# A change to a kernel

A Trainium2 kernel in raw Bass. Each change is traced through the code before it is run; then its result is given, and at the end why.

## The inputs

From the reference program:

~~~python
kernel_name = 'mk_vit_tower_postln_d4_tok_img1024_r4_c03c64'
~~~

The reference program's inputs, by name, type and shape:

~~~text
x: float32 [32, 3, 128, 128]
L0_tok_W: float32 [256, 768]
L0_tok_b: float32 [256]
L0_attn_qkv_w: float32 [768, 256]
L0_attn_q_norm_w: float32 [16]
L0_attn_q_norm_b: float32 [16]
L0_attn_k_norm_w: float32 [16]
L0_attn_k_norm_b: float32 [16]
L0_attn_proj_w: float32 [256, 256]
L0_attn_proj_b: float32 [256]
L0_ffn_norm_scale: float32 [256]
L0_ffn_w_router: float32 [8, 256]
L0_ffn_w_up: float32 [8, 1408, 256]
L0_ffn_w_down: float32 [8, 256, 704]
L1_attn_Wq: float32 [256, 256]
L1_attn_Wk: float32 [256, 256]
L1_attn_Wv: float32 [256, 256]
L1_attn_Wo: float32 [256, 256]
L1_attn_Wbet: float32 [256, 16]
L1_attn_Wf: float32 [256, 16]
L1_attn_norm_w: float32 [256]
L1_ffn_W_r: float32 [256, 256]
L1_ffn_W_k: float32 [256, 256]
L1_ffn_W_v: float32 [256, 256]
L1_ffn_mu_r: float32 [256]
L1_ffn_mu_k: float32 [256]
L2_attn_w_qkv: float32 [768, 256]
L2_attn_w_out: float32 [256, 256]
L2_ffn_controller: float32 [256, 16, 4]
L2_ffn_f1: float32 [256, 16, 4, 64]
L2_ffn_f2: float32 [16, 4, 64, 256]
L2_ffn_bias: float32 [16, 4, 64]
L3_attn_W: float32 [256, 256]
L3_attn_b: float32 [256]
L3_ffn_weight_int8: int8 [256, 256]
L3_ffn_weight_scale: float32 [256, 1]
L3_ffn_bias: float32 [256]
~~~

## The kernel

This version passes the check below. Parts that the changes do not touch are left out, as marked.

~~~python
from contextlib import ExitStack
import concourse.bass as bass
from concourse import mybir
ALU = mybir.AluOpType
ACT = mybir.ActivationFunctionType
AX = mybir.AxisListType
F32 = mybir.dt.float32
BF16 = mybir.dt.bfloat16
I32 = mybir.dt.int32
U32 = mybir.dt.uint32
I8 = mybir.dt.int8
P = 128
D = 256
DC = D // P
IMAGES = 32
TOK = 64
T = IMAGES * TOK // P
PAIR = 2
TURNS = T // PAIR
HEADS = 16
HD = D // HEADS
SLOT = 32
HC = HEADS * SLOT // P
HR = P // SLOT
PATCH = 768
PC = PATCH // P
E = 8
HID = 704
# ... lines 29 to 34 stand in the diff
GPT = P // GROUP
CG = 4
MAGIC = 12582912.0
class Tally:
    def __init__(self, eng, sem, turn=0, per=0):
        self.eng, self.sem, self.base, self.n = eng, sem, turn * per, 0
# ... lines 41 to 43 left out
    def settle(self):
        self.eng.wait_ge(self.sem, self.base + self.n)
def starts_free(eng, sem, n):
    eng.sem_inc(sem, n)
def bcast(ap, axis, n):
    ap = ap.unsqueeze(axis)
# ... lines 50 to 65 left out
def transposes(pe, out, src, ident, chunks):
    for c in range(chunks):
        ins = pe.transpose(out[:, c, :], src[:, c * P:(c + 1) * P], ident)
    return ins
def attention_pe(pe, sem, turn, p, s, B, ident, ident_bf, mask, maskT, stage):
# ... lines 71 to 76 left out
    if stage in ("scores_a", "scores_b", "shifted_a", "shifted_b"):
# ... lines 78 to 84 left out
        rows = HD if first else HD + 1
# ... lines 86 to 115 left out
def attention_act(act, sem, turn, p, s, B, stage, scale):
    v = turn * PAIR + p + 1
    if stage == "copies":
        act.wait_ge(sem("kT_made"), v)
        act.copy(s["kT"].rearrange("p c n -> p (c n)"), B[3]).then_inc(sem("kT_copied"), 1)
        act.wait_ge(sem("qT_made"), v)
        act.copy(s["qT"].rearrange("p c n -> p (c n)"), B[2]).then_inc(sem("qT_copied"), 1)
    if stage == "again":
        act.wait_ge(sem("qmT_made"), v)
        act.copy(s["qT"].rearrange("p c n -> p (c n)"), B[0]).then_inc(sem("qmT_copied"), 1)
# ... lines 126 to 133 left out
    if stage == "oT":
        act.wait_ge(sem("oT_made"), v)
        act.copy(s["oT"], B[0]).then_inc(sem("oT_copied"), 1)
    if stage == "of":
        act.wait_ge(sem("of_made"), v)
        act.copy(s["of"].rearrange("p c n -> p (c n)"), B[2][:, 0:D]).then_inc(sem("of_copied"), 1)
# ... lines 140 to 160 left out
def score_matmuls(pe, S, QT, KT, masks=None):
# ... lines 162 to 164 left out
    for hf in range(DC):
        for r in range(HR):
            rows = slice(SLOT * r, SLOT * (r + 1))
            for i in range(2):
                at = slice(i * TOK, (i + 1) * TOK)
                ins = pe.matmul(S[at, r, hf * KEYS:(hf + 1) * KEYS], QT[rows, hf, at],
                                KT[rows, hf, i, :, :].rearrange("p e k -> p (e k)"),
# ... lines 172 to 175 left out
        ins = pe.transpose(out[:, c * P:(c + 1) * P], probs[:, c * P:(c + 1) * P], ident)
    return ins
def weigh_values(pe, out, PT, VB):
    for c in range(CHUNKS):
        for i in range(2):
            at = slice(i * TOK, (i + 1) * TOK)
            ins = pe.matmul(out[at, c * 2 * VW:(c + 1) * 2 * VW], PT[:, c, at],
                            VB[:, i, c, :, :].rearrange("p e x -> p (e x)"), start=True, stop=True,
# ... lines 184 to 193 stand in the diff
def scores_view(S):
    return S[:, :, 0:2 * KEYS].rearrange("p r (x k) -> p r x k", k=TOK)
# ... lines 196 to 201 left out
def vit_tower(nc, io, out):
    ctx = ExitStack()
    with ctx:
        def sb(name, shape, dt=F32, where=ctx):
            return where.enter_context(nc.sbuf_tensor(name, shape, dt))
        def dram(name, shape, dt=F32):
            return nc.dram_tensor(name, shape, dt).ap()
        banks = ctx.enter_context(nc.psum_tensor("banks", [P, 8, 512], F32))
        B = [[banks[:, 4 * p + k, :] for k in range(4)] for p in range(PAIR)]
        H = sb("H", [P, T, D])
        ident = sb("ident", [P, P])
        ident_bf = sb("ident_bf", [P, P], BF16)
        minus_half = sb("minus_half", [P, 2 * HEADS])
        loaded = ctx.enter_context(nc.semaphore("constants_loaded"))
        slot_rows = dram("slot_rows", (SLOTS * P, D))
        expert_rows = dram("expert_rows", (SLOTS * P, D))
        io["out"] = out
        with nc.Block() as block:
            @block.sync
            def _(sp):
                sp.dma_start(ident[:, :], io["ident"]).then_inc(loaded, 16)
# ... lines 223 to 225 left out
            def _(dve):
                dve.memset(minus_half[:, :], -0.5)
        scores_all = sb("scores_all", [P, T, E])
        with ExitStack() as normed:
            xn_all = normed.enter_context(nc.sbuf_tensor("xn_all", [P, T, D], F32))
            embed_and_first_attention(nc, io, banks, H, ident, minus_half, scores_all, xn_all, slot_rows)
            first_experts(nc, io, banks, H, ident, minus_half, scores_all, xn_all, slot_rows, expert_rows)
        vit_rest(nc, io, B, banks, H, ident, ident_bf, minus_half)
def rsqrt_pool(pool, sem_in, value, ap, half, sem_out):
    pool.wait_ge(sem_in, value)
    pool.tensor_tensor(ap, ap, half, ALU.pow).then_inc(sem_out, 1)
def attention_buffers(nc, ctx, tag):
    def sb(name, shape):
        return ctx.enter_context(nc.sbuf_tensor(f"{name}_{tag}", shape, F32))
# ... lines 240 to 266 left out
def embed_and_first_attention(nc, io, banks, H, ident, minus_half, scores_all, xn_all, slot_rows):
    with ExitStack() as ctx:
        def sb(name, shape, dt=F32):
            return ctx.enter_context(nc.sbuf_tensor(name, shape, dt))
        sem = Sems(nc, ctx, "a")
# ... lines 272 to 285 left out
        w_mean = sb("w_mean", [P, DC, 2 * HEADS])
        patches = [sb(f"patches{p}", [P, PC, P]) for p in range(SLOTS_IN)]
# ... lines 288 to 294 stand in the diff
        VB = [sb(f"VB{p}", [P, 2, CHUNKS, 2, VW]) for p in range(2)]
        neg = sb("neg", [P, HEADS])
        probs = sb("probs", [P, HEADS * TOK])
        PT = sb("PT", [P, CHUNKS, P])
        den = sb("den", [P, HEADS])
# ... lines 300 to 308 left out
        S = banks[:, 0:4, :]
# ... lines 310 to 328 left out
        def ticks(steps):
            for tick in range(T + 3):
                for lag, step in steps:
                    if 0 <= tick - lag < T:
                        step(tick - lag)
        with nc.Block() as block:
            @block.sync
            def _(sp):
                def load(t):
                    sp.dma_start(patches[t % SLOTS_IN][:, :, :], io["patches"][t, :, :, :]
                                 ).then_inc(sem(f"patches{t % SLOTS_IN}"), 16)
# ... lines 340 to 348 left out
                for t in range(SLOTS_IN, T):
                    sp.wait_ge(sem("embedded"), t - SLOTS_IN + 1)
                    load(t)
            @block.gpsimd
            def _(pool):
                pool.memset(zeros[:, :], 0.0).then_inc(sem("zeroed"), 1)
                pool.wait_ge(sem("zeroed"), 1)
                for k in range(SLOTS // 4):
                    pool.dma_start(slot_rows[k * 4 * P:(k + 1) * 4 * P, :].rearrange("(p r) d -> p (r d)", r=4),
                                   zeros[:, :]).then_inc(sem("slots_cleared"), 16)
                pool.wait_ge(sem("third_weights"), 16 * len(third))
                def residual(t):
                    pool.wait_ge(sem("h_made"), t + 1)
                    if t >= 3:
                        pool.wait_ge(sem("added"), t - 2)
                    pool.tensor_tensor(xb[t % 3][:, :], H[:, t, :], b_proj[:, :], ALU.add).then_inc(sem("biased"), 1)
# ... lines 365 to 379 stand in the diff
                def embed(t):
                    pe.wait_ge(sem(f"patches{t % SLOTS_IN}"), 16 * (t // SLOTS_IN) + 16)
# ... lines 382 to 390 left out
                def turn_h(t):
                    pe.wait_ge(sem("h_made"), t + 1)
                    transposes(pe, halves(HTB), H[:, t, :], ident[:, :], DC).then_inc(sem("hT_made"), 1)
# ... lines 394 to 402 left out
                def queries_keys(t):
# ... lines 404 to 406 left out
                    if t:
                        pe.wait_ge(sem("qk_scaled"), t)
# ... lines 409 to 411 left out
                def values(t):
# ... lines 413 to 416 left out
                    value_matmuls(pe, V, hT, w_qkv[:, :, 2 * D:3 * D]).then_inc(sem("v_made"), 1)
# ... lines 418 to 423 left out
                def turn_qk(t):
                    pe.wait_ge(sem("qk_scaled"), t + 1)
# ... lines 426 to 451 left out
            def _(act):
                def copy_oT(t):
                    act.wait_ge(sem("oT_made"), t + 1)
                    act.copy(oT[:, :, :], halves(OT)).then_inc(sem("oT_copied"), 1)
                def copy_hT(t):
                    act.wait_ge(sem("hT_made"), t + 1)
                    if t:
                        act.wait_ge(sem("v_made"), t)
                    act.copy(hT[:, :, :], halves(HTB)).then_inc(sem("hT_copied"), 1)
                def squares(t):
                    act.wait_ge(sem("qk_made"), t + 1)
                    if t:
                        act.wait_ge(sem("head_sum"), t)
                    act.square(sq[:, :], QK).then_inc(sem("squared"), 1)
# ... lines 466 to 471 stand in the diff
                        act.wait_ge(sem("VB_cleared"), 1)
                    else:
                        act.wait_ge(sem("o_made"), t - 1)
                    for e in range(2):
                        at = slice(e * TOK, (e + 1) * TOK)
                        ins = act.copy(VB[t % 2][at, :, :, e, 0:HD],
                                       V[at, :].rearrange("p (i c x) -> p i c x", i=2, x=HD))
                    ins.then_inc(sem("v_copied"), 1)
                def copy_xnT(t):
                    act.wait_ge(sem("xnT_made"), t + 1)
                    act.copy(xnT[:, :, :], halves(XNT)).then_inc(sem("xnT_copied"), 1)
                def copy_PT(t):
                    act.wait_ge(sem("PT_made"), t + 1)
                    act.copy(PT[:, 0:4, :].rearrange("p c n -> p (c n)"), PTB[:, 0:4 * P]).then_inc(sem("PT_low"), 1)
                def copy_qk(t):
                    act.wait_ge(sem("qkT_made"), t + 1)
                    act.activation(QT[:, :, :], halves(QKT[:, 0:D]), ACT.Identity, bias=head_w[:, 1:2],
                                   scale=head_w[:, 0:1]).then_inc(sem("qT_copied"), 1)
                    for e in range(2):
                        ins = act.activation(KT[:, :, :, e, :].rearrange("p c i k -> p (c i) k"),
                                             QKT[:, D:2 * D].rearrange("p (c k) -> p c k", k=TOK), ACT.Identity,
                                             bias=k_cols[:, 1, e:e + 1], scale=k_cols[:, 0, e:e + 1])
                    ins.then_inc(sem("kT_copied"), 1)
                def rms(t):
                    act.wait_ge(sem("ln_done"), t + 1)
# ... lines 497 to 504 stand in the diff
                def embedded(t):
                    dve.wait_ge(sem("embedded"), t + 1)
                    dve.tensor_tensor(H[:, t, :], X, b_tok[:, :], ALU.add).then_inc(sem("h_made"), 1)
# ... lines 508 to 517 left out
                def shift(t):
# ... lines 519 to 523 left out
                        dve.wait_ge(sem("PT_made"), t)
                    dve.tensor_tensor(by_head_key(probs[:, :]), scores_view(S), bcast(by_head(neg[:, :]), 3, TOK),
# ... lines 526 to 539 stand in the diff
                    dve.tensor_tensor(per_head(qk[:, :]), per_head(QK), bcast(rstd[:, :], 2, HD), ALU.mult
                                      ).then_inc(sem("qk_scaled"), 1)
# ... lines 542 to 555 left out
                                      ).then_inc(sem("o_divided"), 1)
                def scaled(t):
# ... lines 558 to 563 stand in the diff
                for i, b in enumerate(VB):
                    for e in range(2):
                        ins = dve.memset(b[e * TOK:(e + 1) * TOK, :, :, e, HD], 1.0)
                ins.then_inc(sem("VB_cleared"), 1)
# ... lines 568 to 585 left out
                dve.tensor_copy(scores_all[:, :, :].rearrange("p t e -> p (t e)"), ROUTED).then_inc(sem("scores_kept"), 1)
                dve.wait_ge(sem("scores_kept"), 1)
def layer_norm(dve, sem, turn, tally, s, eps, dst, name="ln"):
# ... lines 589 to 601 left out
def first_experts(nc, io, banks, H, ident, minus_half, scores_all, xn_all, slot_rows, expert_rows):
    with ExitStack() as ctx:
# ... lines 604 to 619 stand in the diff
        top = sb("top", [P, T, 8])
        which = sb("which", [P, T, 8], U32)
        which_f = sb("which_f", [P, T, 2])
        ramp = sb("ramp", [P, E])
        before = sb("before", [P, P])
# ... lines 625 to 627 left out
        full = sb("full", [P, T])
        tile_no = sb("tile_no", [P, SLOTS])
        hot = sb("hot", [P, 2, T, E])
        both = sb("both", [P, T, E])
# ... lines 632 to 642 left out
        past = sb("past", [P, SLOTS, E])
        tile_f = sb("tile_f", [P, SLOTS])
        constants = [(ramp, "ramp"), (before, "before"), (ones, "ones"), (keep, "keep"), (keep_e, "keep_e"),
                     (full, "full"), (tile_no, "tile_no")]
        rank_bank, total_bank = banks[:, 0, 0:T * E], banks[:, 1, 0:T * E]
        with nc.Block() as block:
            @block.sync
# ... lines 650 to 664 stand in the diff
                act.activation(gate[:, 1, :], gate[:, 1, :], ACT.Exp).then_inc(sem("tops_exp"), 1)
            @block.tensor
# ... lines 667 to 673 left out
            def _(dve):
                tally = Tally(dve, sem("dve_route"))
                for t in range(T):
                    tally.mark(dve.max(top[:, t, :], scores_all[:, t, :]))
# ... lines 678 to 734 left out
                tally.mark(dve.tensor_copy(slot[:, :, :], slot_f[:, :, :]))
                tally.settle()
def deal_rows(nc, sem, xn, slot_rows, slot):
    with nc.Block() as block:
        @block.gpsimd
        def _(pool):
            for t in range(T):
                for k in range(2):
                    pool.indirect_dma_start(
# ... lines 744 to 866 stand in the diff
            return ctx.enter_context(nc.sbuf_tensor(name, shape, dt))
        got = [[sb(f"got{p}{k}", [P, D]) for k in range(2)] for p in range(PAIR)]
# ... lines 869 to 871 left out
        with nc.Block() as block:
            @block.gpsimd
            def _(pool):
                for t in range(T):
# ... lines 876 to 878 left out
                    for k in range(2):
                        pool.indirect_dma_start(
                            out=got[p][k][:, :], out_offset=None, in_=expert_rows,
                            in_offset=bass.IndirectOffsetOnAxis(ap=slot[:, k, t:t + 1].bitcast(U32), axis=0)
                        ).then_inc(sem(f"got{p}{k}"), 16)
                    if p == 1 and t >= 3:
                        for q in tiles:
                            rsqrt_pool(pool, sem("ln_var"), t - 3 + q + 1, s[q]["agg"][:, 1:2], minus_half[:, 0:1],
                                       sem("ln_rstd"))
                for q in tiles:
                    rsqrt_pool(pool, sem("ln_var"), T - 1 + q, s[q]["agg"][:, 1:2], minus_half[:, 0:1],
                               sem("ln_rstd"))
# ... lines 891 to 923 left out
def delta_projections(nc, io, banks, H, ident, chains, rates):
    with ExitStack() as ctx:
        def sb(name, shape, dt=F32):
            return ctx.enter_context(nc.sbuf_tensor(name, shape, dt))
        sem = Sems(nc, ctx, "p")
# ... lines 929 to 938 left out
        with nc.Block() as block:
            @block.sync
            def _(sp):
                sp.dma_start(w[:, :, :], io["delta_w"]).then_inc(sem("weights"), 16)
                sp.dma_start(w_rate[:, :, :], io["rate_w"]).then_inc(sem("weights"), 16)
                for m in range(6):
                    starts_free(sp, sem(f"stored{m}"), 128)
                starts_free(sp, sem("rate_stored"), 32)
                with sp.Fori(0, CG) as g:
                    for m in range(6):
                        sp.wait_ge(sem(f"made{m}"), g + 2)
                        half = m % 2
                        for b in range(IMAGES // CG):
                            dst = outs[m // 2][bass.ds(g, 1), half * 8:half * 8 + 8, :, b, :].rearrange(
                                "g h d t -> (g h d) t")
                            sp.dma_start(dst, made[m][:, b * TOK:(b + 1) * TOK]).then_inc(sem(f"stored{m}"), 16)
# ... lines 955 to 959 left out
                for m in range(6):
                    sp.wait_ge(sem(f"stored{m}"), (CG + 1) * 128)
# ... lines 962 to 985 left out
            def _(act):
# ... lines 987 to 989 left out
                with act.Fori(0, CG) as g:
                    act.wait_ge(sem("xT_made"), g + 2)
                    act.copy(xT[:, :, :], banks[:, 0:2, :]).then_inc(sem("xT_copied"), 1)
# ... lines 993 to 997 left out
                    for m in range(4, 6):
                        act.wait_ge(sem("qkv_made"), g * 6 + m + 1)
                        act.wait_ge(sem(f"stored{m}"), g * 128 + 128)
                        act.copy(made[m][:, :], banks[:, 2 + m, :]).then_inc(sem(f"made{m}"), 1)
                    act.wait_ge(sem("rate_logits"), g + 1)
                    act.wait_ge(sem("rate_stored"), g * 32 + 32)
                    act.activation(rate[:, :], banks[0:2 * HEADS, 0, :], ACT.Sigmoid).then_inc(sem("rate_made"), 1)
            @block.vector
            def _(dve):
                for m in range(4):
                    starts_free(dve, sem(f"made{m}"), 1)
                with dve.Fori(0, CG) as g:
                    dve.wait_ge(sem("xT_made"), g + 1)
                    dve.tensor_scalar(x[:, :, :], H[:, bass.ds(g * NT, NT), :], 1.0, None, ALU.mult).then_inc(sem("x_copied"), 1)
                    for m in range(4):
                        dve.wait_ge(sem("sigmoid"), g * 4 + m + 1)
                        dve.wait_ge(sem(f"stored{m}"), g * 128 + 128)
# ... lines 1015 to 1032 left out
def delta_rule(nc, banks, ident, chains, rates):
    with ExitStack() as ctx:
        def sb(name, shape, dt=F32):
            return ctx.enter_context(nc.sbuf_tensor(name, shape, dt))
        sem = Sems(nc, ctx, "d")
# ... lines 1038 to 1046 left out
        S = [state(0), state(2)]
# ... lines 1048 to 1060 left out
        with nc.Block() as block:
# ... lines 1062 to 1072 left out
                             ).then_inc(sem("stored"), 16)
                sp.wait_ge(sem("stored"), 16)
                sp.wait_ge(sem("loaded_v"), 16)
            @block.scalar
            def _(act):
# ... lines 1078 to 1084 left out
                for t in range(TOK):
                    act.wait_ge(sem("prod_made"), t + 1)
                    for g in range(CG):
                        ins = act.activation(faded[:, g, :, :].rearrange("p v k -> p (v k)"),
                                             S[t % 2][:, g, :, :].rearrange("p v k -> p (v k)"), ACT.Copy,
                                             scale=rate[:, g, 1, t:t + 1])
# ... lines 1091 to 1166 left out
def middle_layers(nc, io, banks, H, ident, ident_bf, minus_half, o_chains, perm_t, sel):
    with ExitStack() as ctx:
        def sb(name, shape, dt=F32):
            return ctx.enter_context(nc.sbuf_tensor(name, shape, dt))
        sem = Sems(nc, ctx, "b")
# ... lines 1172 to 1192 left out
        gate = sb("gate_b", [P, D])
# ... lines 1194 to 1210 left out
        S = banks[:, 0:4, :]
# ... lines 1212 to 1233 left out
        def ticks(steps):
            for tick in range(T + 5):
                for lag, step in steps:
                    if 0 <= tick - lag < T:
                        step(tick - lag)
        with nc.Block() as block:
            @block.sync
            def _(sp):
                def load(t):
                    for i in range(2):
                        sp.dma_start(oTc[t % SLOTS_IN][:, :, i * TOK:(i + 1) * TOK],
                                     images[t * 2 + i, :, :, :].rearrange("c f t -> f c t")
                                     ).then_inc(sem(f"o_in{t % SLOTS_IN}"), 16)
# ... lines 1247 to 1256 left out
            def _(pool):
# ... lines 1258 to 1270 left out
                def rstd(n):
                    def step(t):
                        pool.wait_ge(sem(f"ln{n}_var"), t + 1)
                        pool.tensor_tensor(agg[n][:, 1:2], agg[n][:, 1:2], minus_half[:, 0:1], ALU.pow
                                           ).then_inc(sem(f"ln{n}_rstd"), 1)
# ... lines 1276 to 1278 left out
            def _(pe):
# ... lines 1280 to 1326 left out
                def select(t):
# ... lines 1328 to 1332 left out
                    for c in range(DC):
                        for k in range(2):
                            rows = slice(k * TOK, (k + 1) * TOK)
# ... lines 1336 to 1385 left out
            def _(act):
# ... lines 1387 to 1409 left out
                def exponent(t):
                    act.wait_ge(sem("shifted"), t + 1)
                    act.activation(probs[:, :], probs[:, :], ACT.Exp, scale=HD ** -0.5).then_inc(sem("probs"), 1)
                def store_selected(t):
                    act.wait_ge(sem("selected"), t + 1)
                    for k in range(2):
                        at = t * GPT + 4 * k
# ... lines 1417 to 1424 left out
                def copy_qk(t):
# ... lines 1426 to 1429 left out
                    for e in range(2):
                        ins = act.activation(KT[:, :, :, e, :].rearrange("p c i k -> p (c i) k"),
                                             QKT[:, D:2 * D].rearrange("p (c k) -> p c k", k=TOK), ACT.Copy,
                                             scale=parity[:, e:e + 1])
                    ins.then_inc(sem("qkT_copied"), 1)
                def copy_oT(t):
# ... lines 1436 to 1439 left out
                def copy_v(t):
# ... lines 1441 to 1443 left out
                    for e in range(2):
                        at = slice(e * TOK, (e + 1) * TOK)
# ... lines 1446 to 1559 left out
def mixed_experts(nc, io, banks, sel, inter):
    QUAD = 4
    with ExitStack() as ctx:
        def sb(name, shape, dt=F32):
            return ctx.enter_context(nc.sbuf_tensor(name, shape, dt))
        sem = Sems(nc, ctx, "x")
        f1 = [sb(f"f1_{p}", [P, DC, FE]) for p in range(QUAD)]
        f2 = [sb(f"f2_{p}", [FE, D]) for p in range(QUAD)]
        bias = sb("bias_x", [FE, ME])
        inner = [sb(f"inner{p}", [FE, T * GPT]) for p in range(QUAD)]
        res = [sb(f"res_x{p}", [P, D]) for p in range(QUAD)]
        tiles = range(QUAD)
        with nc.Block() as block:
# ... lines 1573 to 1601 left out
            def _(act):
                act.wait_ge(sem("bias"), 16)
# ... lines 1604 to 1606 left out
                with act.Fori(0, ME // QUAD) as turn:
                    for p in tiles:
                        act.wait_ge(sem(f"hidden{p}"), turn + 1)
                        act.activation(inner[p][:, :], banks[0:FE, 2 * p, 0:P], ACT.Relu,
                                       bias=bias[:, bass.ds(turn * QUAD + p, 1)]).then_inc(sem(f"inner{p}"), 1)
# ... lines 1612 to 1626 left out
def mix_back_and_scan(nc, io, B, H, ident, minus_half, inter, perm_t, biggest):
    with ExitStack() as ctx:
        def sb(name, shape, dt=F32):
            return ctx.enter_context(nc.sbuf_tensor(name, shape, dt))
        sem = Sems(nc, ctx, "e")
# ... lines 1632 to 1645 left out
        with nc.Block() as block:
# ... lines 1647 to 1657 left out
            def _(pool):
                with pool.Fori(0, TURNS) as turn:
                    for name in ("ln1", "ln2"):
                        for p in tiles:
                            rsqrt_pool(pool, sem(name + "_var"), turn * 2 + p + 1, s[p]["agg"][:, 1:2],
                                       minus_half[:, 0:1], sem(name + "_rstd"))
# ... lines 1664 to 1691 left out
            def _(act):
                act.wait_ge(sem("weights"), 16 * len(weights))
                with act.Fori(0, TURNS) as turn:
# ... lines 1695 to 1698 left out
                    for p in tiles:
                        act.wait_ge(sem("lam_logits"), turn * 2 + p + 1)
                        for m in range(DC):
                            ins = act.activation(lam[p][:, m, :], B[p][2][:, m * P:(m + 1) * P], ACT.Sigmoid,
                                                 bias=b_lam[:, m:m + 1])
# ... lines 1704 to 1750 left out
def int8_layer(nc, io, B, H, ident_bf, minus_half, biggest):
    with ExitStack() as ctx:
        def sb(name, shape, dt=F32):
            return ctx.enter_context(nc.sbuf_tensor(name, shape, dt))
        sem = Sems(nc, ctx, "q")
# ... lines 1756 to 1758 left out
        bias = sb("bias_q", [P, D])
        top = sb("top_q", [P, 1])
        scale = sb("scale_q", [P, 1])
# ... lines 1762 to 1765 left out
        res = [sb(f"res_q{p}", [P, D]) for p in range(PAIR)]
# ... lines 1767 to 1771 left out
        with nc.Block() as block:
# ... lines 1773 to 1786 left out
            def _(pool):
                pool.wait_ge(sem("row_max"), 1)
                pool.partition_all_reduce(scale[:, :], top[:, :], P, bass.bass_isa.ReduceOp.max).then_inc(sem("max"), 1)
                with pool.Fori(0, TURNS) as turn:
                    for p in tiles:
                        rsqrt_pool(pool, sem("ln_var"), turn * 2 + p + 1, s[p]["agg"][:, 1:2], minus_half[:, 0:1],
                                   sem("ln_rstd"))
# ... lines 1794 to 1808 left out
            def _(act):
                act.wait_ge(sem("weights"), 16 * len(weights))
                act.copy(w[:, :, :], w8[:, :, :].bitcast(I8)).then_inc(sem("w_ready"), 1)
                with act.Fori(0, TURNS) as turn:
                    for p in tiles:
                        act.wait_ge(sem("qT_made"), turn * 2 + p + 1)
                        act.copy(qT[p][:, :, :].rearrange("p c n -> p (c n)"), TB[p]).then_inc(sem("qT_copied"), 1)
            @block.vector
            def _(dve):
# ... lines 1818 to 1825 left out
                with dve.Fori(0, TURNS) as turn:
# ... lines 1827 to 1837 left out
                    for p in tiles:
                        dve.wait_ge(sem("sums"), turn * 2 + p + 1)
                        tally.mark(dve.scalar_tensor_tensor(out=s[p]["r"], in0=B[p][1][:, 0:D], scalar=scale[:, 0:1],
                                                            in1=w_scale[:, :], op0=ALU.mult, op1=ALU.mult))
                    tally.settle()
                    for p in tiles:
                        tally.mark(dve.tensor_tensor(s[p]["r"], s[p]["r"], bias[:, :], ALU.add))
                    tally.settle()
                    for p in tiles:
                        tally.mark(dve.tensor_tensor(s[p]["r"], s[p]["r"], H[:, bass.ds(turn * 2 + p, 1), :]
# ... lines 1848 to 1851 left out
                    layer_norm(dve, sem, turn, tally, s, 1e-5, [res[p][:, :] for p in tiles])
                    dve.wait_ge(sem("ln_done"), turn * 2 + 2)
                    assert tally.n == PER_Q, tally.n
# ... lines 1855 to 1861 stand in the diff
        return np.broadcast_to(np.asarray(v, np.float32)[None, :], (P, len(v)))
    def columns(v):
        return v.reshape(DC, P).T
    order = [8 * hf + 2 * r + e for e in range(2) for r in range(HR) for hf in range(DC)]
    by_parity = np.concatenate([np.arange(HD) + HD * h for h in order])
    order = [8 * hf + 2 * r + e for r in range(HR) for hf in range(DC) for e in range(2)]
    by_chunk = np.concatenate([np.arange(HD) + HD * h for h in order])
    qkv = a("L0_attn_qkv_w").T
    qkv = np.concatenate([qkv[:, 0:2 * D], qkv[:, 2 * D:][:, by_parity]], 1)
# ... lines 1871 to 1874 left out
    control = a("L2_ffn_controller").reshape(D, ME)
# ... lines 1876 to 1920 left out
def laid_out(inputs):
    import numpy as np
    def a(name):
        return np.asarray(inputs[name])
    def rows(w):
# ... lines 1926 to 1959 left out
    io = {n: nc.dram_tensor("in_" + n, a.shape, mybir.dt.from_np(a.dtype), kind="ExternalInput").ap()
          for n, a in arrays.items()}
# ... lines 1962 to 1965 left out
~~~

## The check

Each version is built for the chip and then run in the instruction-level simulator with its race detector on. The run must end, and the outputs must be finite and agree with the reference within bounds. A version can fail by a data race, a semaphore race, a deadlock, NaN or inf, wrong values, a read of memory that it has not written, or a refusal by the build. The simulator fills memory that was never written with NaN and refuses most reads of bytes that still belong to an earlier tile.

## Change 1, to the kernel above

~~~diff
--- before.py
+++ after.py
@@ -29,6 +29,7 @@
 HIDC = -(-HID // P)
 HLAST = HID - (HIDC - 1) * P
 SLOTS = 40
+USED = 2 * T + E - 1
 ME = 64
 FE = 64
 GROUP = 16
@@ -184,10 +185,10 @@
                             skip_group_check=True)
     return ins
 def value_matmuls(pe, out, xT, w_v):
-    for e in range(2):
-        for i in range(2):
-            at = slice(i * TOK, (i + 1) * TOK)
-            for c in range(DC):
+    for i in range(2):
+        at = slice(i * TOK, (i + 1) * TOK)
+        for c in range(DC):
+            for e in range(2):
                 ins = pe.matmul(out[e * TOK:(e + 1) * TOK, i * P:(i + 1) * P], xT[:, c, at],
                                 w_v[:, c, e * P:(e + 1) * P], start=(c == 0), stop=(c == 1), skip_group_check=True)
     return ins
@@ -288,7 +289,9 @@
         hT = sb("hT", [P, DC, P])
         sq = sb("sq", [P, 2 * D])
         hs = sb("hs", [P, 2 * HEADS])
-        rstd = sb("rstd", [P, 2 * HEADS])
+        rstd, head_var, log_var, guess, newton = (sb(n, [P, 2 * HEADS]) for n in (
+            "rstd", "head_var", "log_var", "guess", "newton"))
+        head_eps = sb("head_eps", [P, 1])
         qk = sb("qk", [P, 2 * D])
         QT = sb("QT", [P, DC, P])
         KT = sb("KT", [P, DC, 2, 2, TOK])
@@ -365,15 +368,10 @@
                 def ln_rstd(t):
                     pool.wait_ge(sem("ln_var"), t + 1)
                     pool.tensor_tensor(agg[:, 1:2], agg[:, 1:2], minus_half[:, 0:1], ALU.pow).then_inc(sem("ln_rstd"), 1)
-                def head_rstd(t):
-                    pool.wait_ge(sem("head_var"), t + 1)
-                    if t:
-                        pool.wait_ge(sem("qk_scaled"), t)
-                    pool.tensor_tensor(rstd[:, :], hs[:, :], minus_half[:, :], ALU.pow).then_inc(sem("head_rstd"), 1)
                 def rms_rstd(t):
                     pool.wait_ge(sem("rms_ready"), t + 1)
                     pool.tensor_tensor(ss[:, :], ss[:, :], minus_half[:, 0:1], ALU.pow).then_inc(sem("rms_rstd"), 1)
-                ticks([(0, residual), (2, ln_rstd), (0, head_rstd), (2, rms_rstd)])
+                ticks([(0, residual), (2, ln_rstd), (2, rms_rstd)])
                 pool.wait_ge(sem("slots_cleared"), 16 * (SLOTS // 4))
             @block.tensor
             def _(pe):
@@ -466,6 +464,14 @@
                 def exponent(t):
                     act.wait_ge(sem("shifted"), t + 1)
                     act.activation(probs[:, :], probs[:, :], ACT.Exp, scale=HD ** -0.5).then_inc(sem("probs"), 1)
+                def head_guess(t):
+                    act.wait_ge(sem("head_sum"), t + 1)
+                    if t:
+                        act.wait_ge(sem("head_rstd"), t)
+                    act.activation(log_var[:, :], hs[:, :], ACT.Ln, bias=head_eps[:, :], scale=1.0 / HD
+                                   ).then_inc(sem("head_log"), 1)
+                    act.wait_ge(sem("head_log"), t + 1)
+                    act.activation(guess[:, :], log_var[:, :], ACT.Exp, scale=-0.5).then_inc(sem("head_guess"), 1)
                 def copy_v(t):
                     act.wait_ge(sem("v_made"), t + 1)
                     if t < 2:
@@ -497,8 +503,10 @@
                     if t:
                         act.wait_ge(sem("xn_made"), t)
                     act.activation(sq2[:, :], H[:, t, :], ACT.Square, accum_out=ss[:, :]).then_inc(sem("rms_sum"), 1)
+                act.preload_act_table_set("natural_log_exp_and_others")
                 act.wait_ge(sem("k_cols"), 1)
-                ticks([(2, copy_oT), (0, copy_hT), (0, squares), (1, exponent), (0, copy_v), (3, copy_xnT),
+                act.wait_ge(sem("VB_cleared"), 1)
+                ticks([(2, copy_oT), (0, copy_hT), (0, squares), (1, exponent), (0, head_guess), (0, copy_v), (3, copy_xnT),
                        (1, copy_PT), (0, copy_qk), (2, rms)])
             @block.vector
             def _(dve):
@@ -526,14 +534,28 @@
                                       ALU.add).then_inc(sem("shifted"), 1)
                 def head_sums(t):
                     dve.wait_ge(sem("squared"), t + 1)
+                    if t:
+                        dve.wait_ge(sem("head_log"), t)
                     dve.tensor_reduce(hs[:, :], per_head(sq[:, :]), AX.X, ALU.add).then_inc(sem("head_sum"), 1)
                     dve.wait_ge(sem("head_sum"), t + 1)
-                    dve.tensor_scalar(hs[:, :], hs[:, :], 1.0 / HD, 1e-5, ALU.mult, ALU.add).then_inc(sem("head_var"), 1)
+                    if t:
+                        dve.wait_ge(sem("head_rstd"), t)
+                    dve.tensor_scalar(head_var[:, :], hs[:, :], 1.0 / HD, 1e-5, ALU.mult, ALU.add
+                                      ).then_inc(sem("head_var"), 1)
                 def normed(t):
                     dve.wait_ge(sem("ln_rstd"), t + 1)
                     dve.tensor_scalar(H[:, t, :], r[:, :], agg[:, 0:1], agg[:, 1:2], ALU.subtract, ALU.mult
                                       ).then_inc(sem("ln_done"), 1)
                 def scale_heads(t):
+                    dve.wait_ge(sem("head_guess"), t + 1)
+                    dve.tensor_tensor(newton[:, :], guess[:, :], guess[:, :], ALU.mult).then_inc(sem("newton_a"), 1)
+                    dve.wait_ge(sem("newton_a"), t + 1)
+                    dve.wait_ge(sem("head_var"), t + 1)
+                    dve.scalar_tensor_tensor(out=newton[:, :], in0=newton[:, :], scalar=-0.5, in1=head_var[:, :],
+                                             op0=ALU.mult, op1=ALU.mult).then_inc(sem("newton_b"), 1)
+                    dve.wait_ge(sem("newton_b"), t + 1)
+                    dve.scalar_tensor_tensor(out=rstd[:, :], in0=newton[:, :], scalar=1.5, in1=guess[:, :],
+                                             op0=ALU.add, op1=ALU.mult).then_inc(sem("head_rstd"), 1)
                     dve.wait_ge(sem("head_rstd"), t + 1)
                     if t:
                         dve.wait_ge(sem("qkT_made"), t)
@@ -558,6 +580,7 @@
                     dve.wait_ge(sem("rms_rstd"), t + 1)
                     dve.scalar_tensor_tensor(out=xn_all[:, t, :], in0=H[:, t, :], scalar=ss[:, :], in1=rms_w[:, :],
                                              op0=ALU.mult, op1=ALU.mult).then_inc(sem("xn_made"), 1)
+                dve.memset(head_eps[:, :], 1e-5)
                 for b in VB:
                     dve.memset(b[:], 0.0).then_inc(sem("VB_zero"), 1)
                 dve.wait_ge(sem("VB_zero"), 2)
@@ -604,16 +627,14 @@
         def sb(name, shape, dt=F32, where=ctx):
             return where.enter_context(nc.sbuf_tensor(name, shape, dt))
         sem = Sems(nc, ctx, "m")
-        w_up = sb("w_up", [P, E * DC, 2 * HID])
-        w_down = sb("w_down", [P, E * HIDC, D])
         slot = sb("slot", [P, 2, T], I32)
         gate = sb("gate", [P, 2, T])
         tile_at = sb("tile_at", [P, SLOTS], I32)
-        route(nc, io, sem, banks, scores_all, slot, gate, tile_at, w_up, w_down)
+        route(nc, io, sem, banks, scores_all, slot, gate, tile_at)
         deal_rows(nc, sem, xn_all, slot_rows, slot)
-        run_experts(nc, io, sem, banks, ident, w_up, w_down, tile_at, slot_rows, expert_rows)
+        run_experts(nc, io, sem, banks, ident, tile_at, slot_rows, expert_rows)
         collect_rows(nc, sem, H, minus_half, gate, slot, expert_rows)
-def route(nc, io, sem, banks, scores_all, slot, gate, tile_at, w_up, w_down):
+def route(nc, io, sem, banks, scores_all, slot, gate, tile_at):
     with ExitStack() as ctx:
         def sb(name, shape, dt=F32):
             return ctx.enter_context(nc.sbuf_tensor(name, shape, dt))
@@ -650,15 +671,8 @@
             def _(sp):
                 for dst, name in constants:
                     sp.dma_start(dst[:], io[name]).then_inc(sem("constants"), 16)
-                for e in range(E):
-                    sp.dma_start(w_up[:, DC * e:DC * (e + 1), :], io["up_w"][:, e, :, :]).then_inc(sem("up"), 16)
             @block.scalar
             def _(act):
-                for e in range(E):
-                    act.dma_start(w_down[:, HIDC * e:HIDC * e + HIDC - 1, :], io["down_w"][:, e, 0:HIDC - 1, :]
-                                  ).then_inc(sem("down"), 16)
-                    act.dma_start(w_down[0:HLAST, HIDC * (e + 1) - 1, :], io["down_w"][0:HLAST, e, HIDC - 1, :]
-                                  ).then_inc(sem("down"), 16)
                 act.wait_ge(sem("scores_shifted"), 1)
                 act.activation(shifted[:, :, :], shifted[:, :, :], ACT.Exp).then_inc(sem("scores_exp"), 1)
                 act.wait_ge(sem("tops_shifted"), 1)
@@ -744,123 +758,135 @@
                         out=slot_rows, out_offset=bass.IndirectOffsetOnAxis(ap=slot[:, k, t:t + 1].bitcast(U32), axis=0),
                         in_=xn[:, t, :], in_offset=None).then_inc(sem("dealt"), 16)
             pool.wait_ge(sem("dealt"), 16 * 2 * T)
-def run_experts(nc, io, sem, banks, ident, w_up, w_down, tile_at, slot_rows, expert_rows):
+def run_experts(nc, io, sem, banks, ident, tile_at, slot_rows, expert_rows):
     with ExitStack() as ctx:
         def sb(name, shape, dt=F32):
             return ctx.enter_context(nc.sbuf_tensor(name, shape, dt))
-        rows = [sb(f"rows{p}", [P, D]) for p in range(2)]
+        DEEP = 3
+        w_up = [sb(f"w_up{p}", [P, DC, 2 * HID]) for p in range(DEEP)]
+        w_down = [sb(f"w_down{p}", [P, HIDC, D]) for p in range(DEEP)]
+        rows = [sb(f"rows{p}", [P, D]) for p in range(DEEP)]
         rowsT = [sb(f"rowsT{p}", [P, DC, P]) for p in range(2)]
-        silu = [sb(f"silu{p}", [P, HID]) for p in range(2)]
+        silu = [sb(f"silu{p}", [P, HIDC, P]) for p in range(2)]
         hT = [sb(f"hT{p}", [P, HIDC, P]) for p in range(2)]
         res = [sb(f"res{p}", [P, D]) for p in range(2)]
         UP = [banks[:, 3 * p:3 * p + 3, :].rearrange("p b n -> p (b n)")[:, 0:2 * HID] for p in range(2)]
-        XT = [banks[:, 3 * p, 0:D] for p in range(2)]
-        HT = banks[:, 6:8, :].rearrange("p b n -> p (b n)")[:, 0:HIDC * P]
         Y = banks[:, 6, 0:D]
-        cuts = [(n, min(n + 512, 2 * HID)) for n in range(0, 2 * HID, 512)]
-        def steps(eng, step):
-            with eng.Fori(0, SLOTS // 2 - 1) as turn:
-                for p in range(2):
-                    step(turn * 2 + p, p, turn, True, True)
-            for j in range(SLOTS // 2 * 2 - 2, SLOTS):
-                step(j, j % 2, j // 2, j + 1 < SLOTS, j + 2 < SLOTS)
+        XT = banks[:, 7, 0:D]
+        FULL = HIDC - 1
         with nc.Block() as block:
             @block.sync
             def _(sp):
-                def load(j, p, turn):
-                    sp.wait_ge(sem("rowsT_made"), j + 1)
-                    sp.dma_start(rows[p][:, :], slot_rows[bass.ds(j * P, P), :]).then_inc(sem(f"rows{p}"), 16)
-                with sp.Fori(0, SLOTS // 2) as turn:
-                    for p in range(2):
-                        load(turn * 2 + p, p, turn)
-                if SLOTS % 2:
-                    load(SLOTS - 1, 0, SLOTS // 2)
+                for j in range(USED):
+                    p = j % DEEP
+                    e = sp.value_load(tile_at[0:1, j:j + 1], min_val=0, max_val=E - 1)
+                    if j >= DEEP:
+                        sp.wait_ge(sem("rowsT_made"), j - DEEP + 1)
+                    sp.dma_start(rows[p][:, :], slot_rows[j * P:(j + 1) * P, :]).then_inc(sem(f"rows{p}"), 16)
+                    if j >= DEEP:
+                        sp.wait_ge(sem("up_made"), j - DEEP + 1)
+                    sp.dma_start(w_up[p][:, :, :], io["up_w"][:, bass.ds(e, 1), :, :].rearrange("p e c n -> p (e c) n")
+                                 ).then_inc(sem(f"up_in{p}"), 16)
+                    if j >= DEEP:
+                        sp.wait_ge(sem("y_made"), j - DEEP + 1)
+                    sp.dma_start(w_down[p][:, :, :],
+                                 io["down_w"][:, bass.ds(e, 1), :, :].rearrange("p e c n -> p (e c) n")
+                                 ).then_inc(sem(f"down_in{p}"), 16)
             @block.tensor
             def _(pe):
-                def turn_rows(j, p, turn):
-                    pe.wait_ge(sem(f"rows{p}"), turn * 16 + 16)
-                    transposes(pe, XT[p].rearrange("p (c n) -> p c n", c=DC), rows[p], ident[:, :], DC
+                def turn_rows(j):
+                    pe.wait_ge(sem(f"rows{j % DEEP}"), 16 * (j // DEEP) + 16)
+                    if j:
+                        pe.wait_ge(sem("rowsT_copied"), j)
+                    transposes(pe, XT.rearrange("p (c n) -> p c n", c=DC), rows[j % DEEP], ident[:, :], DC
                                ).then_inc(sem("rowsT_made"), 1)
-                def up(j, p):
-                    e = pe.value_load(tile_at[0:1, bass.ds(j, 1)], min_val=0, max_val=E - 1)
+                def up(j):
+                    w, x, out = w_up[j % DEEP], rowsT[j % 2], UP[j % 2]
+                    pe.wait_ge(sem(f"up_in{j % DEEP}"), 16 * (j // DEEP) + 16)
                     pe.wait_ge(sem("rowsT_copied"), j + 1)
-                    for c in range(DC):
-                        w = w_up[:, bass.ds(e * DC + c, 1), :].rearrange("p c n -> p (c n)")
-                        for a, b in cuts:
-                            ins = pe.matmul(UP[p][:, a:b], rowsT[p][:, c, :], w[:, a:b], start=(c == 0), stop=(c == 1))
+                    if j >= 2:
+                        pe.wait_ge(sem("h_made"), j - 1)
+                    for m in range(2 * FULL + 1):
+                        for c in range(DC):
+                            ins = pe.matmul(out[:, m * P:(m + 1) * P], w[:, c, m * P:(m + 1) * P], x[:, c, :],
+                                            start=(c == 0), stop=(c == 1))
+                        if m == 3:
+                            ins.then_inc(sem("gate_made"), 1)
+                        if m == 6:
+                            ins.then_inc(sem("tail_made"), 1)
                     ins.then_inc(sem("up_made"), 1)
-                def step(j, p, turn, up_ahead, rows_ahead):
-                    if up_ahead:
-                        up(j + 1, 1 - p)
-                    pe.wait_ge(sem("h_ready"), j + 1)
-                    pe.wait_ge(sem("y_copied"), j + 1)
+                def down(j):
+                    pe.wait_ge(sem(f"down_in{j % DEEP}"), 16 * (j // DEEP) + 16)
+                    pe.wait_ge(sem("h_made"), j + 1)
+                    if j:
+                        pe.wait_ge(sem("y_copied"), j)
                     for c in range(HIDC):
-                        n = P if c < HIDC - 1 else HLAST
-                        ins = pe.transpose(HT[0:n, c * P:(c + 1) * P], silu[p][:, c * P:c * P + n], ident[:, :])
-                    ins.then_inc(sem("hT_made"), 1)
-                    if rows_ahead:
-                        turn_rows(j + 2, p, turn + 1)
-                    e = pe.value_load(tile_at[0:1, bass.ds(j, 1)], min_val=0, max_val=E - 1)
-                    pe.wait_ge(sem("hT_low"), j + 1)
-                    pe.wait_ge(sem("hT_high"), j + 1)
-                    for c in range(HIDC):
-                        n = P if c < HIDC - 1 else HLAST
-                        w = w_down[:, bass.ds(e * HIDC + c, 1), :].rearrange("p c n -> p (c n)")
-                        ins = pe.matmul(Y, hT[p][0:n, c, :], w[0:n, :], start=(c == 0), stop=(c == HIDC - 1))
+                        n = P if c < FULL else HLAST
+                        ins = pe.matmul(Y, hT[j % 2][0:n, c, :], w_down[j % DEEP][0:n, c, :], start=(c == 0),
+                                        stop=(c == FULL))
                     ins.then_inc(sem("y_made"), 1)
-                starts_free(pe, sem("rowsT_made"), 2)
-                turn_rows(0, 0, 0)
-                turn_rows(1, 1, 0)
-                pe.wait_ge(sem("up"), 16 * E)
-                pe.wait_ge(sem("down"), 2 * 16 * E)
-                up(0, 0)
-                steps(pe, step)
+                turn_rows(0)
+                turn_rows(1)
+                up(0)
+                for j in range(USED):
+                    if j + 2 < USED:
+                        turn_rows(j + 2)
+                    if j + 1 < USED:
+                        up(j + 1)
+                    down(j)
             @block.scalar
             def _(act):
-                def copy_rows(j, p):
-                    act.wait_ge(sem("rowsT_made"), j + 3)
-                    act.copy(rowsT[p][:, :, :].rearrange("p c n -> p (c n)"), XT[p]).then_inc(sem("rowsT_copied"), 1)
-                def gate(j, p):
-                    act.wait_ge(sem("up_made"), j + 1)
-                    act.activation(silu[p][:, :], UP[p][:, HID:2 * HID], ACT.Silu).then_inc(sem("silu"), 1)
-                def step(j, p, turn, up_ahead, rows_ahead):
-                    if up_ahead:
-                        gate(j + 1, 1 - p)
-                    act.wait_ge(sem("hT_made"), j + 1)
-                    act.copy(hT[p][:, 0:4, :].rearrange("p c n -> p (c n)"), HT[:, 0:4 * P]
-                             ).then_inc(sem("hT_low"), 1)
-                    if rows_ahead:
-                        copy_rows(j + 2, p)
-                    act.wait_ge(sem("y_made"), j + 1)
-                    act.wait_ge(sem(f"stored{p}"), turn * 16 + 16)
-                    act.copy(res[p][:, :], Y).then_inc(sem("y_copied"), 1)
-                    act.wait_ge(sem("y_copied"), j + 2)
-                    act.dma_start(expert_rows[bass.ds(j * P, P), :], res[p][:, :]).then_inc(sem(f"stored{p}"), 16)
-                starts_free(act, sem("y_copied"), 1)
+                def copy_rows(j):
+                    act.wait_ge(sem("rowsT_made"), j + 1)
+                    if j >= 2:
+                        act.wait_ge(sem("up_made"), j - 1)
+                    act.copy(rowsT[j % 2][:, :, :].rearrange("p c n -> p (c n)"), XT).then_inc(sem("rowsT_copied"), 1)
+                def gate(j):
+                    out, s = UP[j % 2], silu[j % 2]
+                    act.wait_ge(sem("gate_made"), j + 1)
+                    if j >= 2:
+                        act.wait_ge(sem("h_made"), j - 1)
+                    act.activation(s[:, 0:4, :].rearrange("p c n -> p (c n)"), out[:, 0:4 * P], ACT.Silu)
+                    act.wait_ge(sem("tail_made"), j + 1)
+                    act.activation(s[:, 4, :], out[:, 4 * P:5 * P], ACT.Silu)
+                    act.activation(s[0:HLAST, 5, :], out[HLAST:P, 5 * P:6 * P], ACT.Silu).then_inc(sem("silu"), 1)
+                def store(j):
+                    act.wait_ge(sem("y_copied"), j + 1)
+                    act.dma_start(expert_rows[j * P:(j + 1) * P, :], res[j % 2][:, :]
+                                  ).then_inc(sem(f"stored{j % 2}"), 16)
+                copy_rows(0)
+                copy_rows(1)
+                gate(0)
+                for j in range(USED):
+                    if j + 2 < USED:
+                        copy_rows(j + 2)
+                    if j + 1 < USED:
+                        gate(j + 1)
+                    store(j)
                 for p in range(2):
-                    starts_free(act, sem(f"stored{p}"), 16)
-                copy_rows(0, 0)
-                copy_rows(1, 1)
-                gate(0, 0)
-                steps(act, step)
-                for p in range(2):
-                    act.wait_ge(sem(f"stored{p}"), 16 * ((SLOTS + 1 - p) // 2) + 16)
+                    act.wait_ge(sem(f"stored{p}"), 16 * ((USED + 1 - p) // 2))
             @block.vector
             def _(dve):
-                def hidden(j, p):
+                def hidden(j):
+                    out, s, h = UP[j % 2], silu[j % 2], hT[j % 2]
                     dve.wait_ge(sem("silu"), j + 1)
-                    dve.tensor_tensor(silu[p][:, :], UP[p][:, 0:HID], silu[p][:, :], ALU.mult
-                                      ).then_inc(sem("h_ready"), 1)
-                def step(j, p, turn, up_ahead, rows_ahead):
-                    if up_ahead:
-                        hidden(j + 1, 1 - p)
-                    dve.wait_ge(sem("hT_made"), j + 1)
-                    dve.tensor_copy(hT[p][:, 4:HIDC - 1, :].rearrange("p c n -> p (c n)"),
-                                    HT[:, 4 * P:(HIDC - 1) * P]).then_inc(sem("hT_mid"), 1)
-                    dve.tensor_copy(hT[p][0:HLAST, HIDC - 1, :], HT[0:HLAST, (HIDC - 1) * P:HIDC * P]
-                                    ).then_inc(sem("hT_high"), 1)
-                hidden(0, 0)
-                steps(dve, step)
+                    if j >= 2:
+                        dve.wait_ge(sem("y_made"), j - 1)
+                    dve.tensor_tensor(h[0:HLAST, 5, :], out[0:HLAST, 5 * P:6 * P], s[0:HLAST, 5, :], ALU.mult)
+                    dve.tensor_tensor(h[:, 4, :], out[:, 6 * P:7 * P], s[:, 4, :], ALU.mult)
+                    dve.wait_ge(sem("up_made"), j + 1)
+                    dve.tensor_tensor(h[:, 0:4, :].rearrange("p c n -> p (c n)"), out[:, 7 * P:11 * P],
+                                      s[:, 0:4, :].rearrange("p c n -> p (c n)"), ALU.mult).then_inc(sem("h_made"), 1)
+                def result(j):
+                    dve.wait_ge(sem("y_made"), j + 1)
+                    if j >= 2:
+                        dve.wait_ge(sem(f"stored{j % 2}"), 16 * (j // 2))
+                    dve.tensor_copy(res[j % 2][:, :], Y).then_inc(sem("y_copied"), 1)
+                hidden(0)
+                for j in range(USED):
+                    if j + 1 < USED:
+                        hidden(j + 1)
+                    result(j)
 def collect_rows(nc, sem, H, minus_half, gate, slot, expert_rows):
     with ExitStack() as ctx:
         def sb(name, shape, dt=F32):
@@ -1855,7 +1881,10 @@
 PER_Q = 14
 def laid_out_more(inputs, a, rows, wide, tok):
     import numpy as np
-    up = a("L0_ffn_w_up").transpose(2, 0, 1).reshape(DC, P, E, 2 * HID).transpose(1, 2, 0, 3)
+    val, gate = np.split(a("L0_ffn_w_up"), 2, axis=1)
+    full = (HIDC - 1) * P
+    up = np.concatenate([gate[:, 0:full], val[:, full:], gate[:, full:], val[:, full - P:full], val[:, 0:full - P]], 1)
+    up = up.transpose(2, 0, 1).reshape(DC, P, E, 2 * HID).transpose(1, 2, 0, 3)
     down = np.pad(a("L0_ffn_w_down").transpose(2, 0, 1), ((0, HIDC * P - HID), (0, 0), (0, 0)))
     down = down.reshape(HIDC, P, E, D).transpose(1, 2, 0, 3)
     def line(v):
~~~

### Trace

1. The hunks in order.
- `USED = 2 * T + E - 1` is 39; `SLOTS` stays 40.
- `value_matmuls` loops i, c, e instead of e, i, c, into the same V bank.
- New SBUF tensors `head_var`, `log_var`, `guess`, `newton`, `head_eps`; the pool step `head_rstd` goes.
- Scalar gains `head_guess`, a table preload and a wait on `VB_cleared`.
- Vector's `head_sums` and `scale_heads` now compute rstd by one Newton step.
- `route` loses its weight loads.
- `run_experts` is rewritten: per-tile weights three deep, transposed hidden layer in `UP` (banks 0-2 and 3-5), Y in bank 6, XT in bank 7, new semaphores.
- The host reorders the columns of `up`.

2. Is 39 tiles enough? There are 32 images of 64 tokens, two experts each: 4096 rows, 32 full tiles, with at most 7 extra partial tiles over 8 experts. 39 covers every dealt slot.

3. Does the new order in `value_matmuls` lose a partial sum? For i=0: c=0 starts e=0 (partitions 0-63), then e=1 (64-127); c=1 adds to each. The Trainium skill's PSUM page says that a start clears bits over the bank on the quadrants written. The e halves lie in different quadrants. At i=1 a start clears bits of finished columns only, and the data stays. Nothing is lost.

4. Newton arithmetic: `guess` = exp(-0.5 ln(hs/16 + 1e-5)); `newton` = guess², then -0.5·guess²·var; rstd = (newton + 1.5)·guess. That is the right step for the inverse root, on the variance that pow used before.

5. Reuse of its buffers at t=1. `head_sums(1)` waits `head_log` >= 1 before rewriting hs, so Ln(0) has read it. `head_var` waits `head_rstd` >= 1, after its reader in tick 0. `head_guess(1)` waits `head_rstd` >= 1 before rewriting `log_var` and `guess`. Exp waits for its own Ln through `head_log` >= t+1. On Vector, each read-after-write has `newton_a`, `newton_b` or `head_rstd` between. At t=15 the counts are the same shifted.

6. `head_eps` is written by a Vector memset with no increment. Scalar waits `VB_cleared`, raised by a later Vector memset in the same queue, after a wait on `VB_zero`. VectorE is strict FIFO per the Trainium skill, so the bytes are written before the first Ln.

7. Can the engines circle? Scalar's tick order is exponent(t-1), then head_guess(t). `exponent` waits `shifted` from Vector, and Vector's `scale_heads(t)` waits `head_guess`. If Vector issues `scale_heads(t)` before `shift(t-1)`, they lock. Vector's step list is among the left-out lines, so this stays open and the verdict does not rest on it.

8. Removed weights: the waits on `up` and `down` in `run_experts` go together with their DMAs. No printed wait is orphaned. The pool step goes with its only increment of `head_rstd`, which Vector now supplies.

9. Loads on sync. j=0,1,2 fill slots 0-2 with no wait. j=3 waits `rowsT_made` >= 1, `up_made` >= 1, `y_made` >= 1, the readers of slot 0. j=38 (slot 2) waits for 36 of each, the readers of tile 35. Each DMA semaphore has one load in flight: the next is issued only after a consumer that waited for the previous one. `tile_at` comes from the earlier block. Whether 39 values from `value_load` fit the registers is not shown.

10. Engine order in `run_experts`. Tensor at j issues turn_rows(j+2), up(j+1), down(j); Scalar copy_rows(j+2), gate(j+1), store(j); Vector hidden(j+1), result(j). At j=0: turn_rows(2) needs `rowsT_copied` 2, given in Scalar's prologue; up(1) needs the same; gate(1) and hidden(1) follow; down(0) needs `h_made` 1 from hidden(0). At j=1 up(2) needs `h_made` >= 1. At j=38 only down, store and result remain. The final waits ask 320 for `stored0` (20 stores) and 304 for `stored1` (19). It ends.

11. Column layout against the host. `HLAST` is 64. Chunks 0-4 are gate 0:640; chunk 5 holds value tail on partitions 0-63 and gate tail on 64-127; chunk 6 is value 512:640; chunks 7-10 are value 0:512. The activation reads `out[HLAST:P, 5 * P:6 * P]` and writes partitions 0-63, starts at quadrant edges. Vector multiplies matching chunks, one PSUM input each. Values agree with silu(gate)·value.

12. Which banks does a tile of `UP` span? A bank has 512 fp32 columns, so chunks 0-3 are in the first bank, 4-7 in the second, 8-10 in the third. `if m == 3: ins.then_inc(sem("gate_made"), 1)` falls at the end of the first bank: Scalar's read of `out[:, 0:4 * P]` shares no bank with chunk 4 onward.

13. `if m == 6: ins.then_inc(sem("tail_made"), 1)` falls one chunk short of the second bank's end. Is chunk 7 kept away from the readers? For j=0: after `tail_made` 1, Tensor goes straight on to m=7, two fp32 matmuls into columns 896:1024 of bank 1, partitions 0-127. Scalar passes `act.wait_ge(sem("tail_made"), j + 1)` and reads columns 512:640 of bank 1, then 640:768 on partitions 64-127. Nothing orders that read with m=7: the next semaphore from Tensor is `up_made`, after m=10, and Scalar does not wait on it before that read.

14. Vector is exposed too. After `silu`, it reads `out[0:HLAST, 5 * P:6 * P]` and `out[:, 6 * P:7 * P]`, both bank 1, before `dve.wait_ge(sem("up_made"), j + 1)`. The bytes are disjoint from chunk 7, but the PSUM page states that two engines on one bank and quadrant collide even at disjoint columns, and that the guard must be by bank. For odd j the bank is 4. Timing makes the overlap likely: m=7 starts as soon as `tail_made` fires, and Scalar's first activation can be finished by then, as six matmuls (m=4 to 6) ran beside it.

15. Other banks: Y (6) is read by Vector while Tensor may write XT (7) or the other `UP`; XT is read by Scalar while Tensor writes `UP`. `down(j)` waits `y_copied` >= j, and `turn_rows(j)` waits `rowsT_copied` >= j. These close.

16. Weighing: one fault follows from printed lines on every tile, Scalar's (then Vector's) read of the second `UP` bank unordered with the chunk-7 matmuls. The Vector step order and the register count are open but not shown to fail. The forecast is a data race, as a PSUM bank conflict, first met at tile 0 in `gate(0)`; the remaining doubt is whether disjoint columns of a bank are reported.

Verdict before the run: it fails with a data race (chance of passing: 36 in 100).

### Result

The version failed with a data race.

~~~text
PsumBankConflict: PSUM bank conflict (core 0): Activation READ(banks) and the earlier PE WRITE(banks) both use PSUM bank 1, partitions 0-31, and nothing orders them: the earlier instruction is PE instruction #1143 and engine Activation is only synchronized with PE instructions through #1141.
Prior Instruction I-4045 :  PE Matmult out=[dt.float32@banks_set+896:[[4096, 128], [1, 128]]] in=[dt.float32@rowsT0_set+128:[[256, 128], [1, 128]], dt.float32@w_up0_set+2304:[[2816, 128], [1, 128]]] start_tensor_calc=False stop_tensor_calc=True tile_size=(128, 128) tile_position=(0, 0) 
Current Instruction I-5508 : ACT Activation wait:S[m_tail_made]>=1 out=[dt.float32@silu0_set+512:[[768, 128], [1, 128]]] in=[dt.float32@banks_set+512:[[4096, 128], [1, 128]], 0, 1, 0] func=ActivationFunctionType.Silu 
~~~

## Trying a fix

Steps 12 to 14 found this. The Activation read at column 512 (chunk 4, partitions 0-127) is ordered only through PE #1141; PE #1143 at `banks_set+896` is chunk 7's c=1 matmul, still in bank 1. `tail_made` must follow chunk 7, the last chunk in that bank; this also orders Vector's two early reads.

~~~diff
--- before.py
+++ after.py
@@ -813,5 +813,5 @@
                         if m == 3:
                             ins.then_inc(sem("gate_made"), 1)
-                        if m == 6:
+                        if m == 7:
                             ins.then_inc(sem("tail_made"), 1)
                     ins.then_inc(sem("up_made"), 1)
~~~

With `tail_made` on chunk 7's last matmul, all writes to the second `UP` bank precede the reads by Scalar and, through `silu`, by Vector. Chunks 8 to 10 use the third bank, and Vector reads chunk 7 onward only after `up_made`. The count stays one per tile, and Tensor needs no new wait before chunk 7, so no cycle arises. Bank 4 is covered alike for odd tiles. What remains is a later fault, in values or in a left-out part, that the early stop at tile 0 hid. Chance of passing: 88 in 100.

The patched version passed the check.

The pass confirms that no unordered access to a `UP` bank remains in the simulator, and that no later fault was hidden behind tile 0; the patched version was not run on a chip. The patch cures the fault: every bank-1 or bank-4 write of a tile now precedes its tail reads. It gives up only the overlap of those reads with chunk 7, and keeps the early releases after the first and second banks.

## Why change 1 failed

The deciding rule is that two engines must not use one PSUM bank and quadrant unordered, even at disjoint columns. It comes from the message and the Trainium skill's PSUM page. In the old kernel Scalar waited for `up_made`, raised after all the matmuls of a tile, and Vector's read followed through `silu`. On a chip an overlap would raise `PSUM_COLLISION` and mostly give wrong read data, by that page; not run there.

The trace in hindsight. Step 13 decided it, on the bank split of step 12. Step 5's list of Vector's read-after-write waits is incomplete: the reads of `hs` and `head_var` are guarded by `head_sum` and `head_var`. Step 13's column numbers count from the start of `UP[0]`, since a bank has only 512 fp32 columns. Step 14 puts the guard too strictly: the PSUM page asks for it by bank and quadrant, and calls the guard by bank the simple version.

The first result settles step 16's doubt: disjoint columns of one bank are reported. The pass settles, for the simulator, step 7's Vector order and step 9's register count, both resting on left-out lines or an unseen limit. Step 14's remark on likely timing was a guess, which the ordering fault does not need.

To carry over. When one semaphore for a whole PSUM result is split into early releases, check that each release falls after the last matmul of that result into every bank and quadrant that is read on the strength of that release, not only after the columns read.
